# A change to a kernel

A Trainium2 kernel in raw Bass. Each change is traced through the code before it is run; then its result is given, and at the end why.

## The inputs

From the reference program:

~~~python
kernel_name = 'mk_hybrid_d1_jaxref_r8_484a71'
~~~

The reference program's inputs, by name, type and shape:

~~~text
L0_attn_a_x: float32 [4, 256, 512]
L0_attn_a_w_attn: float32 [1536, 512]
L0_attn_a_w_proj: float32 [512, 512]
L0_attn_a_adapter_wte: float32 [10, 512]
L0_attn_a_gating: float32 [1]
L0_attn_b_in_proj_w: float32 [18560, 512]
L0_attn_b_conv_w: float32 [10240, 1, 4]
L0_attn_b_conv_b: float32 [10240]
L0_attn_b_dt_bias: float32 [128]
L0_attn_b_A_log: float32 [128]
L0_attn_b_D: float32 [128]
L0_attn_b_norm_w: float32 [8192]
L0_attn_b_out_w: float32 [512, 8192]
L0_ffn_weight: float32 [512, 512]
L0_ffn_bias: float32 [512]
L0_ffn_centroids: float32 [64, 512]
L0_ffn_assignments: int32 [512]
~~~

## The kernel

This version passes the check below. Parts that the changes do not touch are left out, as marked.

~~~python
from contextlib import ExitStack
import numpy as np
import concourse.bass as bass
from concourse import mybir
F32 = mybir.dt.float32
F32R = mybir.dt.float32r
BF16 = mybir.dt.bfloat16
I32 = mybir.dt.int32
ALU = mybir.AluOpType
ACT = mybir.ActivationFunctionType
AX = mybir.AxisListType
P = 128
B, T, C = 4, 256, 512
ROWS = B * T
NT = ROWS // P
KT = C // P
EPS = 1e-5
MASKED = -1e30
HEADS, HD = 32, 16
SLOT = 32
HG = HEADS // 4
NPRE = 10
PG = 4
NCL = 64
THRESHOLD = 0.01
TEMPERATURE = 0.1
MH, MP, MN, MG, MK = 128, 64, 128, 8, 4
PAIRS = MH // 2 // MG
NXT = MH * MP // P
GHEADS = MH // MG
BLK = 3 * P
GS = MH * MP // MG
def at_least(engine, semaphore, value):
    if isinstance(value, int) and value <= 0:
        return
    engine.wait_ge(semaphore, value)
def layernorm_stats(nc, dve, x, t, stats, mv, s, base):
    dve.bn_stats(stats[:, t, :], x[:, t, :]).then_inc(s["stat"], 1)
    dve.wait_ge(s["stat"], 2 * (base + t) + 1)
    dve.bn_aggr(mv[:, t, :], stats[:, t, :]).then_inc(s["stat"], 1)
def layernorm_rstd(pool, t, mv, mhalf, s, base):
    pool.wait_ge(s["stat"], 2 * (base + t + 1))
# ... lines 43 to 48 stand in the diff
    ln = Shared()
    n = NT if full else 2
    ln.n = n
    ln.stats = ctx.enter_context(nc.sbuf_tensor(tag + "_stats", [P, NT, 6], F32))
    ln.mv = ctx.enter_context(nc.sbuf_tensor(tag + "_mv", [P, NT, 2], F32))
    ln.xn = ctx.enter_context(nc.sbuf_tensor(tag + "_xn", [P, 2, C], F32))
# ... lines 55 to 70 stand in the diff
        for k in range(KT):
            last = pe.transpose(sh.ps[:, ln.bank0 + t % 2, k * P:(k + 1) * P],
                                ln.xn[:, t % 2, k * P:(k + 1) * P], sh.ident[:, :])
        last.then_inc(ln.s["turned"], 1)
    def place(t):
        return slice((t % ln.n) * P, (t % ln.n + 1) * P)
    def psum(t):
        return sh.ps[:, ln.bank0 + t % 2, :].rearrange("p (k c) -> p k c", k=KT)
    def hi_act(act, t):
        act.wait_ge(ln.s["turned"], t + 1)
        act.copy(ln.hi[:, :, place(t)], psum(t)).then_inc(ln.s["hi"], 1)
    def lo_dve(dve, t):
# ... lines 83 to 89 stand in the diff
    for k in range(tiles):
        (lh, ll), (rh, rl) = lhs(k), rhs(k)
        pe.matmul(out, lh, rh, start=(k == 0), stop=False)
        pe.matmul(out, lh, rl, start=False, stop=False)
        last = pe.matmul(out, ll, rh, start=False, stop=(k == tiles - 1))
    return last
def setup(nc, sh, block, x_in):
    made, xin = sh.sem("setup_made"), sh.x_arrived
    @block.sync
    def _(sp):
        for t in range(NT):
            sp.dma_start(sh.x[:, t, :], x_in[t * P:(t + 1) * P, :]).then_inc(xin[t], 16)
    @block.gpsimd
    def _(pool):
        pool.memset(sh.mhalf[:, :], -0.5).then_inc(made, 1)
        pool.memset(sh.ident[:, :], 0.0).then_inc(made, 1)
        pool.memset(sh.zeros[:, :], 0.0).then_inc(made, 1)
        pool.wait_ge(made, 3)
        pool.affine_select(out=sh.ident[:, :], in_=sh.ident[:, :], compare_op=ALU.not_equal, fill=1.0,
                           base=0, pattern=[[-1, P]], channel_multiplier=1).then_inc(made, 1)
        pool.affine_select(out=sh.mask_qk[:, :], in_=sh.zeros[:, :], compare_op=ALU.is_ge, fill=MASKED,
                           base=0, pattern=[[-1, P]], channel_multiplier=1).then_inc(made, 1)
        pool.affine_select(out=sh.mask_kq[:, :], in_=sh.zeros[:, :], compare_op=ALU.is_ge, fill=MASKED,
                           base=0, pattern=[[1, P]], channel_multiplier=-1).then_inc(made, 1)
        pool.wait_ge(made, 4)
        pool.tensor_copy(sh.ident16[:, :], sh.ident[:, :]).then_inc(made, 1)
        pool.wait_ge(made, 7)
def build_attention(nc, sh, ins):
    with ExitStack() as ctx:
        def sb(name, shape, dt=F32):
            return ctx.enter_context(nc.sbuf_tensor("att_" + name, shape, dt))
        sem = lambda name: sh.sem("att_" + name)
        ps, x = sh.ps, sh.x
        q_rows = sb("q_rows", [P, NT, HEADS, SLOT])
        kT = sb("kT", [P, HG, ROWS])
        v = sb("v", [P, NT, HEADS, SLOT])
        a_bd = sb("a_bd", [P, HG, 4 * NPRE])
        av_bd = sb("av_bd", [8 * NPRE, PG, 8, HD])
        gate = sb("gate", [P, 1])
        made, misc = sem("made"), sem("misc_in")
        inner = ExitStack()
        def isb(name, shape, dt=F32):
            return inner.enter_context(nc.sbuf_tensor("att_" + name, shape, dt))
        with inner:
            ln = build_layernorm(nc, sh, inner, "ln1", 6, False)
            NRAW = 2
            wq_raw = isb("w_raw", [P, NRAW, C])
            wq_hi, wq_lo = isb("w_hi", [P, 3, KT, C], F32R), isb("w_lo", [P, 3, KT, C], F32R)
            cos, sin = isb("cos", [P, 2, HD]), isb("sin", [P, 2, HD])
            k_rows = isb("k_rows", [P, 2, HEADS, SLOT])
            rot = isb("rot", [P, 2, HEADS, HD])
            pre_raw = isb("pre_raw", [P, KT, P])
            pre_hi, pre_lo = isb("pre_hi", [P, KT, P], F32R), isb("pre_lo", [P, KT, P], F32R)
            ak_rows = isb("ak_rows", [NPRE, HEADS, SLOT])
            av_rows = isb("av_rows", [NPRE, HEADS, HD])
            w_in = [sem(f"w_in{i}") for i in range(NRAW)]
            w_hi_done, w_lo_done = sem("w_hi_done"), sem("w_lo_done")
            pre_done = sem("pre_done")
            proj, rope1, rope2, v_done = sem("proj"), sem("rope1"), sem("rope2"), sem("v_done")
            k_turned, k_out = sem("k_turned"), sem("k_out")
            ad, ad_rows, ad_turned, ad_k, ad_v = (sem("ad"), sem("ad_rows"), sem("ad_turned"), sem("ad_k"),
                                                  sem("ad_v"))
            block = inner.enter_context(nc.Block())
            chunks = [(c, k) for c in range(3) for k in range(KT)]
            @block.sync
            def _(sp):
                for n, (c, k) in enumerate(chunks):
                    at_least(sp, w_lo_done, n - NRAW + 1)
                    sp.dma_start(wq_raw[:, n % NRAW, :], ins["w_attn_T"][k * P:(k + 1) * P, c * C:(c + 1) * C])\
                      .then_inc(w_in[n % NRAW], 16)
                sp.wait_ge(made, 7)
                sp.wait_ge(ad_rows, 2)
                for s in range(8):
                    sp.dma_start(av_bd[s * NPRE:(s + 1) * NPRE, :, s, :],
                                 av_rows[:, s:HEADS:8, :]).then_inc(ad_v, 16)
                sp.wait_ge(ad_v, 8 * 16)
            @block.gpsimd
            def _(pool):
                pool.memset(pre_raw[:, :, :], 0.0).then_inc(made, 1)
                pool.memset(q_rows[:, :, :, HD:SLOT], 0.0).then_inc(made, 1)
                pool.memset(k_rows[:, :, :, HD:SLOT], 0.0).then_inc(made, 1)
                pool.memset(v[:, :, :, HD:SLOT], 0.0).then_inc(made, 1)
                pool.memset(ak_rows[:, :, :], 0.0).then_inc(made, 1)
                pool.memset(a_bd[:, :, :], 0.0).then_inc(made, 1)
                pool.memset(av_bd[:, :, :, :], 0.0).then_inc(made, 1)
                pool.wait_ge(made, 4)
                pool.memset(k_rows[:, :, :, HD:HD + 1], 1.0).then_inc(made, 1)
                pool.memset(v[:, :, :, HD:HD + 1], 1.0).then_inc(made, 1)
                for n, (c, k) in enumerate(chunks):
                    if k == 0 and c < 2:
                        ln.rstd_pool(pool, c)
                    pool.wait_ge(w_hi_done, n + 1)
                    pool.tensor_tensor(wq_lo[:, c, k, :], wq_raw[:, n % NRAW, :], wq_hi[:, c, k, :].bitcast(F32),
                                       ALU.subtract).then_inc(w_lo_done, 1)
                for t in range(2, NT):
                    ln.rstd_pool(pool, t)
                pool.wait_ge(misc, 16 * 4)
                pool.tensor_copy(pre_hi[:, :, :], pre_raw[:, :, :]).then_inc(pre_done, 1)
                pool.wait_ge(pre_done, 1)
                pool.tensor_tensor(pre_lo[:, :, :], pre_raw[:, :, :], pre_hi[:, :, :].bitcast(F32),
                                   ALU.subtract).then_inc(pre_done, 1)
            @block.scalar
            def _(act):
                act.dma_start(cos[:, :, :], ins["cos"]).then_inc(misc, 16)
                act.dma_start(sin[:, :, :], ins["sin"]).then_inc(misc, 16)
                act.wait_ge(made, 1)
                act.dma_start(pre_raw[:, :, 0:NPRE], ins["prefix_T"]).then_inc(misc, 16)
                act.dma_start(gate[:, :], ins["gating"].partition_broadcast(P)).then_inc(misc, 16)
                def split_hi(n):
                    c, k = chunks[n]
                    act.wait_ge(w_in[n % NRAW], 16 * (n // NRAW + 1))
                    act.copy(wq_hi[:, c, k, :], wq_raw[:, n % NRAW, :]).then_inc(w_hi_done, 1)
                def v_out(t):
                    act.wait_ge(proj, 3 * t + 3)
                    act.copy(v[:, t, :, 0:HD], ps[:, (3 * t + 2) % 4, :].rearrange("p (h d) -> p h d", d=HD))\
                       .then_inc(v_done, 1)
                def k_turn_out(t):
                    for half in range(2):
# ... lines 208 to 216 stand in the diff
                for t in range(NT):
# ... lines 218 to 223 stand in the diff
                k_turn_out(NT - 1)
                act.wait_ge(ad, 2)
                act.copy(ak_rows[:, :, 0:HD], ps[0:NPRE, 0, :].rearrange("p (h d) -> p h d", d=HD))\
                   .then_inc(ad_rows, 1)
                act.copy(av_rows[:, :, :], ps[0:NPRE, 1, :].rearrange("p (h d) -> p h d", d=HD))\
                   .then_inc(ad_rows, 1)
                act.wait_ge(ad_turned, 1)
                for s in range(4):
                    act.copy(a_bd[32 * s:32 * s + 32, :, s * NPRE:(s + 1) * NPRE],
                             ps[32 * s:32 * s + 32, 2, 0:HG * NPRE].rearrange("p (g a) -> p g a", a=NPRE))\
                       .then_inc(ad_k, 1)
            @block.vector
            def _(dve):
                def rope(t, which, out):
                    n = 2 * t + which
                    bank = (3 * t + which) % 4
                    src = ps[:, bank, :].rearrange("p (h d) -> p h d", d=HD)
                    co = cos[:, t % 2, :].unsqueeze(1).broadcast_to([P, HEADS, HD])
                    sn = sin[:, t % 2, :].unsqueeze(1).broadcast_to([P, HEADS, HD])
                    dve.wait_ge(proj, 3 * t + which + 1)
                    sc = 0.25 if which == 0 else 1.0
                    dve.scalar_tensor_tensor(out=rot[:, which, :, 0:HD // 2], in0=src[:, :, HD // 2:HD], scalar=-sc,
                                             in1=sn[:, :, 0:HD // 2], op0=ALU.mult, op1=ALU.mult)
                    dve.scalar_tensor_tensor(out=rot[:, which, :, HD // 2:HD], in0=src[:, :, 0:HD // 2], scalar=sc,
                                             in1=sn[:, :, HD // 2:HD], op0=ALU.mult, op1=ALU.mult)
                    dve.scalar_tensor_tensor(out=out, in0=src, scalar=sc, in1=co, op0=ALU.mult, op1=ALU.mult)\
# ... lines 250 to 268 stand in the diff
                    rope(t, 1, k_rows[:, t % 2, :, 0:HD])
            @block.tensor
            def _(pe):
                def project(t):
                    for c in range(3):
                        n = 3 * t + c
                        if t == 0:
                            pe.wait_ge(w_lo_done, KT * (c + 1))
                        if n >= 4:
                            ot, oc = (n - 4) // 3, (n - 4) % 3
                            if oc == 2:
                                pe.wait_ge(v_done, ot + 1)
                            else:
                                pe.wait_ge(rope1, 2 * ot + oc + 1)
                        if c == 0:
                            pe.wait_ge(ln.s["lo"], t + 1)
                        three_pass(pe, ps[:, n % 4, :],
                                   lambda k: (ln.hi[:, k, ln.place(t)], ln.lo[:, k, ln.place(t)]),
                                   lambda k: (wq_hi[:, c, k, :], wq_lo[:, c, k, :])).then_inc(proj, 1)
                def turn_k(t):
                    pe.wait_ge(rope2, 2 * t + 2)
                    for half in range(2):
                        at_least(pe, k_out, 2 * (t - 1) + half + 1)
                        for g in range(4):
                            hg = 4 * half + g
                            last = pe.transpose(ps[:, 4 + half, g * P:(g + 1) * P],
                                                k_rows[:, t % 2, 4 * hg:4 * hg + 4, :], sh.ident[:, :])
                        last.then_inc(k_turned, 1)
                ln.turn_pe(pe, 0)
                for t in range(NT):
                    if t + 1 < NT:
                        ln.turn_pe(pe, t + 1)
                    project(t)
                    if t:
                        turn_k(t - 1)
                turn_k(NT - 1)
                pe.wait_ge(pre_done, 2)
                pe.wait_ge(rope2, 2 * NT)
                pe.wait_ge(v_done, NT)
                for c in range(2):
                    three_pass(pe, ps[:, c, :], lambda k: (pre_hi[:, k, :], pre_lo[:, k, :]),
# ... lines 310 to 326 left out
        with ExitStack() as inner:
# ... lines 328 to 333 left out
            def _(act):
                for n in range(4 * B):
                    b = n // 4
                    if n % 4 == 0:
                        at_least(act, scored, HG * HALVES * (b - 1))
# ... lines 339 to 343 left out
            def _(dve):
# ... lines 345 to 352 left out
            def _(pe):
                def turn_batch(b):
                    for n in range(4 * b, 4 * b + 4):
                        at_least(pe, q_out, n - 1)
                        turn_q(pe, n // 2, n % 2, ps[:, 6 + n % 2, :]).then_inc(q_turned, 1)
                turn_batch(0)
                for u, (b, hg, half) in enumerate(units):
# ... lines 360 to 362 left out
                    at_least(pe, maxed, u - 2)
# ... lines 364 to 424 left out
        def _(sp):
            for k in range(KT):
                at_least(sp, wp_lo, k - 1)
                sp.dma_start(w_raw[:, k % 2, :], ins["w_proj_T"][k * P:(k + 1) * P, :]).then_inc(wp_in[k], 16)
        @block.gpsimd
        def _(pool):
            for k in range(KT):
# ... lines 432 to 434 left out
                pool.tensor_tensor(w_lo[:, k, :], w_raw[:, k % 2, :], w_hi[:, k, :].bitcast(F32), ALU.subtract)\
                    .then_inc(wp_lo, 1)
        @block.scalar
        def _(act):
            for i in range(n_steps):
                if i < NI:
                    act.wait_ge(scored2, i + 1)
                    at_least(act, pv, i - 1)
                    act.activation(probs[:, i % 2, :, :], ps[:, 0:4, 0:BLK], ACT.Exp).then_inc(exped, 1)
                for stage, t in side.get(i, []):
                    if stage == "a_scores":
                        act.wait_ge(aux_free, first_use[(stage, t)] + 1)
                        act.activation(ea[:, t % 2, :, :], ea[:, t % 2, :, :], ACT.Exp,
                                       scale=4.0 / float(np.sqrt(np.float32(C)))).then_inc(a_exp, 1)
        @block.vector
        def _(dve):
            def bank(n):
                return ps[:, 6 + n % 2, :]
            def run(stage, t):
# ... lines 454 to 459 left out
                elif stage == "a_scores":
# ... lines 461 to 463 left out
                    dve.tensor_tensor(ea[:, t % 2, :, :], sc,
                                      am[:, t % 2, :].unsqueeze(2).broadcast_to([P, HEADS, NPRE]),
                                      ALU.subtract).then_inc(aux_free, 1)
                elif stage == "a_turn":
# ... lines 468 to 473 left out
                    dve.tensor_scalar(asum[:, t % 2, :], asum[:, t % 2, :], gate[:, 0:1], None, ALU.mult)\
                       .then_inc(a_sum, 1)
                elif stage == "a_values":
                    dve.wait_ge(a_sum, 3 * t + 3)
                    dve.tensor_tensor(ya[:, t % 3, :, :], bank(n).rearrange("p (h d) -> p h d", d=HD),
                                      asum[:, t % 2, :].unsqueeze(2).broadcast_to([P, HEADS, HD]),
                                      ALU.mult).then_inc(aux_free, 1)
                elif stage == "y_turn":
# ... lines 482 to 487 left out
                    for half in range(2):
                        dve.tensor_tensor(y[:, t % 2, hs[half], :], half_of[half][:, :, 0:HD],
                                          rsum[:, t % 2, hs[half]].unsqueeze(2).broadcast_to([P, 16, HD]),
                                          ALU.mult).then_inc(aux_free, 1)
# ... lines 492 to 494 left out
                elif stage == "y_turn2":
# ... lines 496 to 498 left out
                    dve.tensor_tensor(y_lo[:, t % 2, :, :], src, y_hi[:, t % 2, :, :].bitcast(F32), ALU.subtract)\
# ... lines 500 to 512 left out
        def _(pe):
            def scores(i):
# ... lines 515 to 517 left out
                at_least(pe, exped, i)
# ... lines 519 to 529 left out
            def values(i):
                b, hg = i // HG, i % HG
                pe.wait_ge(exped, i + 1)
                at_least(pe, pv_out, i - 1)
# ... lines 534 to 539 left out
            def run(stage, t):
# ... lines 541 to 553 left out
                for part in range(uses[stage]):
                    at_least(pe, aux_free, n + part - 1)
# ... lines 556 to 591 left out
def build_ffn(nc, sh, ins, tag):
    with ExitStack() as ctx:
        def sb(name, shape, dt=F32):
            return ctx.enter_context(nc.sbuf_tensor(f"{tag}_{name}", shape, dt))
        sem = lambda name: sh.sem(f"{tag}_{name}")
        ps, x = sh.ps, sh.x
        ln = build_layernorm(nc, sh, ctx, tag + "_ln", 6, True)
# ... lines 599 to 602 left out
        bias = sb("bias", [P, C])
        assigned, assigned_f = sb("assigned", [NCL, C], I32), sb("assigned_f", [NCL, C])
        cluster_id = sb("cluster_id", [NCL, 1])
        one_hot = sb("one_hot", [NCL, C], BF16)
        logits_T = sb("logits_T", [NCL, ROWS])
        prob = sb("prob", [P, NT, NCL])
        row = sb("row", [P, 4, NT])
        best = sb("best", [P, NCL])
        best_c = sb("best_c", [NCL, 1])
        chosen = sb("chosen", [NCL, P], BF16)
        mask, bias_m = sb("mask", [P, C]), sb("bias_m", [P, C])
        part = sb("part", [P, 2, C])
        w_in, c_in, misc = sem("w_in"), sem("c_in"), sem("misc_in")
        made, w_hi_done, w_lo_done, c_done = sem("made"), sem("w_hi_done"), sem("w_lo_done"), sem("c_done")
        hot, logits, logits_out, turned = sem("hot"), sem("logits"), sem("logits_out"), sem("turned")
        sm, ex, best_T, mask_ps, masked = sem("sm"), sem("exp"), sem("best_T"), sem("mask_ps"), sem("masked")
        dense, dense_read, summed = sem("dense"), sem("dense_read"), sem("summed")
        BANKS = [3, 4, 5, 0, 1]
        block = ctx.enter_context(nc.Block())
        @block.sync
        def _(sp):
            sp.wait_ge(made, 1)
            sp.dma_start(c_raw[:, :, 0:NCL], ins["centroids_T"]).then_inc(c_in, 16)
            sp.dma_start(w_raw[:, :, :], ins["w_ffn_T"].rearrange("(k p) n -> p k n", p=P)).then_inc(w_in, 16)
            sp.dma_start(assigned[:, :], ins["assignments"].partition_broadcast(NCL)).then_inc(misc, 16)
            sp.dma_start(bias[:, :], ins["ffn_bias"].partition_broadcast(P)).then_inc(misc, 16)
        @block.gpsimd
        def _(pool):
            pool.memset(c_raw[:, :, :], 0.0).then_inc(made, 1)
            pool.iota(cluster_id[:, :], pattern=[[0, 1]], base=0, channel_multiplier=1,
                      allow_small_or_imprecise_dtypes=True).then_inc(made, 1)
            for t in range(2):
                ln.rstd_pool(pool, t)
            pool.wait_ge(c_in, 16)
            pool.tensor_copy(c_hi[:, :, :], c_raw[:, :, :]).then_inc(c_done, 1)
            pool.wait_ge(c_done, 1)
            pool.tensor_tensor(c_lo[:, :, :], c_raw[:, :, :], c_hi[:, :, :].bitcast(F32), ALU.subtract)\
                .then_inc(c_done, 1)
            for t in range(2, NT):
                ln.rstd_pool(pool, t)
            for k in range(KT):
                pool.wait_ge(w_hi_done, k + 1)
                pool.tensor_tensor(w_lo[:, k, :], w_raw[:, k, :], w_hi[:, k, :].bitcast(F32), ALU.subtract)\
# ... lines 646 to 652 stand in the diff
                    act.copy(w_hi[:, t - NT + KT, :], w_raw[:, t - NT + KT, :]).then_inc(w_hi_done, 1)
            for half in range(2):
                act.wait_ge(logits, half + 1)
                act.copy(logits_T[:, half * 512:(half + 1) * 512], ps[0:NCL, half, :]).then_inc(logits_out, 1)
            act.wait_ge(sm, 2)
            act.activation(prob[:, :, :], prob[:, :, :], ACT.Exp, scale=1.0 / TEMPERATURE).then_inc(ex, 1)
# ... lines 659 to 671 stand in the diff
            dve.wait_ge(hot, 1)
            dve.tensor_scalar(one_hot[:, :], assigned_f[:, :], cluster_id[:, 0:1], None, ALU.is_equal)\
                .then_inc(hot, 1)
            lg = ps[:, 2, :].rearrange("p (t c) -> p t c", c=NCL)
            def wide(a):
                return a.unsqueeze(2).broadcast_to([P, NT, NCL])
            dve.wait_ge(turned, 1)
            dve.tensor_reduce(row[:, 0, :], lg, AX.X, ALU.max).then_inc(sm, 1)
            dve.wait_ge(sm, 1)
            dve.tensor_tensor(prob[:, :, :], lg, wide(row[:, 0, :]), ALU.subtract).then_inc(sm, 1)
            dve.wait_ge(ex, 1)
            dve.tensor_reduce(row[:, 1, :], prob[:, :, :], AX.X, ALU.add).then_inc(sm, 1)
            dve.wait_ge(sm, 3)
            dve.reciprocal(row[:, 2, :], row[:, 1, :]).then_inc(sm, 1)
            dve.wait_ge(sm, 4)
            dve.tensor_tensor(prob[:, :, :], prob[:, :, :], wide(row[:, 2, :]), ALU.mult).then_inc(sm, 1)
            dve.wait_ge(sm, 5)
            dve.tensor_reduce(best[:, :], prob[:, :, :].rearrange("p t c -> p c t"), AX.X, ALU.max).then_inc(sm, 1)
            dve.tensor_reduce(row[:, 0, :], prob[:, :, :], AX.X, ALU.max).then_inc(sm, 1)
            dve.wait_ge(sm, 7)
            dve.tensor_scalar(row[:, 3, :], row[:, 0, :], THRESHOLD, None, ALU.is_gt).then_inc(sm, 1)
            dve.wait_ge(best_T, 1)
            dve.tensor_reduce(best_c[:, :], ps[0:NCL, 6, 0:P], AX.X, ALU.max).then_inc(sm, 1)
            dve.wait_ge(sm, 9)
            dve.tensor_scalar(chosen[:, :], sh.zeros[0:NCL, :], best_c[:, 0:1], THRESHOLD, ALU.add, ALU.is_gt)\
                .then_inc(sm, 1)
            dve.wait_ge(mask_ps, 1)
            dve.tensor_copy(mask[:, :], ps[:, 7, :]).then_inc(masked, 1)
            dve.wait_ge(masked, 1)
            dve.tensor_tensor(bias_m[:, :], mask[:, :], bias[:, :], ALU.mult).then_inc(masked, 1)
            dve.wait_ge(masked, 2)
            for t in range(NT):
                hit = row[:, 3, t:t + 1]
                dve.wait_ge(dense, t + 1)
                dve.scalar_tensor_tensor(out=part[:, t % 2, :], in0=ps[:, BANKS[t % 5], :], scalar=hit,
                                         in1=mask[:, :], op0=ALU.mult, op1=ALU.mult).then_inc(dense_read, 1)
                dve.scalar_tensor_tensor(out=x[:, t, :], in0=bias_m[:, :], scalar=hit, in1=x[:, t, :],
                                         op0=ALU.mult, op1=ALU.add).then_inc(summed, 1)
                dve.wait_ge(dense_read, t + 1)
                dve.wait_ge(summed, t + 1)
                dve.tensor_tensor(x[:, t, :], x[:, t, :], part[:, t % 2, :], ALU.add)
        @block.tensor
        def _(pe):
            def cluster_logits(half):
                pe.wait_ge(ln.s["lo"], 4 * half + 4)
# ... lines 717 to 719 left out
                three_pass(pe, ps[:, half, :], lambda k: (c_hi[:, k, :], c_lo[:, k, :]),
                           lambda k: (ln.hi[:, k, cols], ln.lo[:, k, cols])).then_inc(logits, 1)
            def dense_rows(t):
# ... lines 723 to 726 left out
                at_least(pe, dense_read, t - 4)
                three_pass(pe, ps[:, BANKS[t % 5], :],
                           lambda k: (ln.hi[:, k, t * P:(t + 1) * P], ln.lo[:, k, t * P:(t + 1) * P]),
# ... lines 730 to 739 left out
            last.then_inc(turned, 1)
# ... lines 741 to 769 left out
def build_mixer(nc, sh, ins):
    with ExitStack() as ctx:
        def sb(name, shape, dt=F32):
            return ctx.enter_context(nc.sbuf_tensor("mix_" + name, shape, dt))
        sem = lambda name: sh.sem("mix_" + name)
# ... lines 775 to 785 left out
        with ExitStack() as inner:
            def isb(name, shape, dt=F32):
                return inner.enter_context(nc.sbuf_tensor("mdt_" + name, shape, dt))
            ln = build_layernorm(nc, sh, inner, "mln", 6, True, (xnT_hi, xnT_lo))
            w_raw, w_hi, w_lo = isb("dt_raw", [P, KT, P]), isb("dt_hi", [P, KT, P], F32R), isb("dt_lo", [P, KT, P], F32R)
            head = isb("head", [MH, 3])
            z, e, s1, w2, pl = (isb(n, [MH, ROWS]) for n in ("z", "e", "s1", "w2", "poly"))
            dt, da, cum, ones = (isb(n, [MH, ROWS]) for n in ("dt", "da", "cum", "ones"))
            parts = isb("parts", [MH, 3, ROWS], BF16)
            made, w_in, c_in, w_done = sem("dt_made"), sem("dt_w_in"), sem("dt_c_in"), sem("dt_w_done")
            proj, step, ex, split, moved = (sem("dt_proj"), sem("dt_step"), sem("dt_exp"), sem("dt_split"),
                                            sem("dt_moved"))
            turned, read = sem("dt_turned"), sem("dt_read")
            block = inner.enter_context(nc.Block())
            @block.sync
            def _(sp):
                sp.dma_start(w_raw[:, :, :].rearrange("p k c -> p (k c)"), w_stream[0, :, :]).then_inc(w_in, 16)
                sp.dma_start(head[:, 0:1], ins["dt_bias"].unsqueeze(1)).then_inc(c_in, 16)
                sp.dma_start(head[:, 1:2], ins["A_log"].unsqueeze(1)).then_inc(c_in, 16)
                sp.dma_start(consts[:, :, :], ins["consts"]).then_inc(c_in, 16)
                sp.dma_start(lead_w[:, :], ins["lead_w"]).then_inc(c_in, 16)
                sp.dma_start(norm_w[:, :, :], ins["norm_w"]).then_inc(c_in, 16)
                sp.wait_ge(c_in, 5 * 16)
                for part in range(3):
                    sp.wait_ge(split, (1, 3, 5)[part])
                    sp.dma_start(cum_parts[part, :, :], parts[:, part, :]).then_inc(moved, 16)
                sp.wait_ge(moved, 3 * 16)
            @block.gpsimd
            def _(pool):
                pool.memset(sel[:, :, :], 0.0).then_inc(made, 1)
                pool.memset(ones[:, :], 1.0).then_inc(made, 1)
                pool.wait_ge(w_in, 16)
                pool.tensor_copy(w_hi[:, :, :], w_raw[:, :, :]).then_inc(w_done, 1)
                pool.wait_ge(w_done, 1)
                pool.tensor_tensor(w_lo[:, :, :], w_raw[:, :, :], w_hi[:, :, :].bitcast(F32), ALU.subtract)\
                    .then_inc(w_done, 1)
                for t in range(NT):
                    ln.rstd_pool(pool, t)
                for part in range(3):
                    pool.wait_ge(made, 2 + part)
                    pool.affine_select(out=sel[:, :, :], in_=sel[:, :, :], compare_op=ALU.not_equal, fill=1.0,
                                       base=-part * GHEADS, pattern=[[-1, GHEADS], [0, P]], channel_multiplier=1)\
# ... lines 828 to 834 stand in the diff
                act.wait_ge(step, 3)
                act.activation(e[:, :], e[:, :], ACT.Exp).then_inc(ex, 1)
# ... lines 837 to 849 stand in the diff
                    instruction.then_inc(step, 1)
                    dve.wait_ge(step, nstep[0])
                dve.wait_ge(c_in, 5 * 16)
                for half in range(2):
                    dve.wait_ge(proj, half + 1)
                    chained(dve.tensor_scalar(z[:, half * 512:(half + 1) * 512], ps[:, half, :], head[:, 0:1], None,
                                              ALU.add))
                chained(dve.scalar_tensor_tensor(out=e[:, :], in0=z[:, :], scalar=-1.0, in1=z[:, :], op0=ALU.mult,
                                                 op1=ALU.min))
                dve.wait_ge(ex, 2)
                chained(dve.tensor_scalar(s1[:, :], e[:, :], 2.0, None, ALU.add))
                chained(dve.reciprocal(s1[:, :], s1[:, :]))
                chained(dve.tensor_tensor(s1[:, :], s1[:, :], e[:, :], ALU.mult))
                chained(dve.tensor_tensor(w2[:, :], s1[:, :], s1[:, :], ALU.mult))
                chained(dve.tensor_scalar(pl[:, :], w2[:, :], 1.0 / 15.0, None, ALU.mult))
                for n in (13, 11, 9, 7, 5, 3):
                    chained(dve.scalar_tensor_tensor(out=pl[:, :], in0=pl[:, :], scalar=1.0 / n, in1=w2[:, :],
                                                     op0=ALU.add, op1=ALU.mult))
                chained(dve.scalar_tensor_tensor(out=pl[:, :], in0=pl[:, :], scalar=1.0, in1=s1[:, :], op0=ALU.add,
                                                 op1=ALU.mult))
                chained(dve.tensor_scalar(z[:, :], z[:, :], 0.0, None, ALU.max))
                chained(dve.scalar_tensor_tensor(out=dt[:, :], in0=pl[:, :], scalar=2.0, in1=z[:, :], op0=ALU.mult,
                                                 op1=ALU.add))
                chained(dve.tensor_scalar(da[:, :], dt[:, :], head[:, 2:3], -1.0, ALU.mult, ALU.mult))
                dve.wait_ge(made, 2)
                for b in range(B):
                    tb = slice(b * T, (b + 1) * T)
                    chained(dve.tensor_tensor_scan(cum[:, tb], ones[:, tb], da[:, tb], 0.0, ALU.mult, ALU.add))
                dve.tensor_copy(parts[:, 0, :], cum[:, :]).then_inc(split, 1)
                dve.wait_ge(split, 1)
                dve.tensor_tensor(e[:, :], cum[:, :], parts[:, 0, :], ALU.subtract).then_inc(split, 1)
                dve.wait_ge(split, 2)
                dve.tensor_copy(parts[:, 1, :], e[:, :]).then_inc(split, 1)
                dve.wait_ge(split, 3)
                dve.tensor_tensor(s1[:, :], e[:, :], parts[:, 1, :], ALU.subtract).then_inc(split, 1)
                dve.wait_ge(split, 4)
                dve.tensor_copy(parts[:, 2, :], s1[:, :]).then_inc(split, 1)
                for n in range(4):
                    dve.wait_ge(turned, n + 1)
                    dst, scale = ((dt_rows, 1.0), (ncum_rows, -1.0))[n // 2]
                    dve.tensor_scalar(dst[:, 4 * (n % 2):4 * (n % 2) + 4, :],
                                      ps[:, 2 + n, :].rearrange("p (t h) -> p t h", h=MH), scale, None, ALU.mult)
            @block.tensor
            def _(pe):
# ... lines 894 to 896 left out
                for half in range(2):
                    pe.wait_ge(ln.s["lo"], 4 * half + 4)
# ... lines 899 to 902 left out
                for n in range(4):
# ... lines 904 to 909 left out
                    last.then_inc(turned, 1)
# ... lines 911 to 929 left out
        rstd = sb("rstd", [P, NT])
# ... lines 931 to 977 left out
        def _(sp):
            def load_w(n, at):
                at_least(sp, w_lo_done, n - RAW)
                sp.dma_start(w_raw[:, at % RAW, :], w_stream[bass.ds(n, 1), :, :]).then_inc(w_arrived[at % RAW], 16)
            def load_wo(g, k):
                at_least(sp, wo_lo_done, PAIRS * g + k - 1)
                sp.dma_start(wo_raw[:, k % 2, :], wo_stream[bass.ds(PAIRS * g + k, 1), :, :])\
                    .then_inc(wo_arrived[k % 2], 16)
            def body(g, first, last):
                at_least(sp, spread, GHEADS * g)
# ... lines 988 to 1001 left out
        def _(pool):
            def split_w(n, at, uses):
# ... lines 1004 to 1008 left out
                pool.tensor_tensor(w_hi[:, at % 2, :, :], raw, one, ALU.mult).then_inc(w_hi_done, 1)
                pool.wait_ge(w_hi_done, n)
                pool.tensor_tensor(w_lo[:, at % 2, :, :], raw, w_hi[:, at % 2, :, :].bitcast(F32),
                                   ALU.subtract).then_inc(w_lo_done, 1)
# ... lines 1013 to 1016 left out
            def wo_low(g, k):
                pool.wait_ge(wo_hi_done, PAIRS * g + k + 1)
                pool.tensor_tensor(wo_lo[:, k % 4, :], wo_raw[:, k % 2, :], wo_hi[:, k % 4, :].bitcast(F32),
                                   ALU.subtract).then_inc(wo_lo_done, 1)
            def gate_pair(g, k):
                pair = PAIRS * g + k
                for half in range(2):
# ... lines 1024 to 1026 left out
                    pool.tensor_tensor(gated[:, k % 2, cols], xT[:, k % 2, cols], gated[:, k % 2, cols], ALU.mult)\
                        .then_inc(y_gated, 1)
                for half in range(2):
                    cols = slice(half * 512, (half + 1) * 512)
                    pool.wait_ge(g_hi_done, 2 * pair + half + 1)
                    pool.tensor_tensor(g_lo[:, k % 4, cols], gated[:, k % 2, cols],
                                       g_hi[:, k % 4, cols].bitcast(F32), ALU.subtract).then_inc(g_lo_done, 1)
# ... lines 1034 to 1037 left out
            def group_rstd(g, at):
                pool.wait_ge(aux_free, at)
                pool.tensor_tensor(rstd[:, :], rstd[:, :], sh.mhalf[:, 0:1].broadcast_to([P, NT]), ALU.pow)\
# ... lines 1041 to 1067 left out
        def _(act):
            def tap0(n_prod, dst, w, bias, half):
                act.wait_ge(projected, 2 * (n_prod - 1) + half + 1)
                act.activation(dst[:, half * 512:(half + 1) * 512], ps[:, half, :], ACT.Identity,
                               scale=w, bias=bias).then_inc(tapped, 1)
# ... lines 1073 to 1082 left out
            def exps(g, k, a, batches):
# ... lines 1084 to 1086 left out
                for b in batches:
                    last = act.activation(decay[:, a, b, 2 * P:BLK],
                                          ps[:, 2 + b // 2, (b % 2) * T + P:(b % 2 + 1) * T],
                                          ACT.Exp, bias=cur_ncum[:, 2 * b, hc:hc + 1])
                    for i in range(2):
                        diag = decay[:, a, b, i * P:(i + 1) * P]
                        last = act.activation(diag, diag, ACT.Exp, bias=cur_ncum[:, 2 * b + i, hc:hc + 1])
                if batches[-1] == B - 1:
                    last.then_inc(exped, 1)
            def scale_wo(g, k, first):
# ... lines 1097 to 1101 left out
                act.activation(raw, raw, ACT.Identity, scale=cur_norm[:, k:k + 1]).then_inc(wo_scaled, 1)
                act.wait_ge(wo_scaled, n)
                act.activation(wo_hi[:, k % 4, :], raw, ACT.Identity).then_inc(wo_hi_done, 1)
            def high(g, k, first):
                if not (first and k < 4):
                    act.wait_ge(aux, slots_free(g, k))
                for half in range(2):
                    cols = slice(half * 512, (half + 1) * 512)
                    act.wait_ge(y_gated, 2 * (PAIRS * g + k) + half + 1)
                    act.activation(g_hi[:, k % 4, cols], gated[:, k % 2, cols], ACT.Identity).then_inc(g_hi_done, 1)
            def squares_of(g, k, g_next):
                act.wait_ge(y_gated, 2 * (PAIRS * g + k + 1))
                if k:
                    at_least(act, summed, (PAIRS - 1) * g + k - 1)
# ... lines 1116 to 1122 left out
            def body(g, first, last):
                act.wait_ge(cur_ready, g + 1)
                for k in range(PAIRS):
                    has_next = not (last and k == PAIRS - 1)
                    buf = (k + 1) % 2
                    if has_next:
                        w, bias = cur_conv(("x", k + 1))
                        tap = lambda half: tap0(n_product(g, ("x", k + 1)), xT[:, buf, :], w, bias, half)
# ... lines 1131 to 1153 left out
                if not last:
                    for kind, dst in (("b", bT), ("c", cT)):
                        w, bias = cur_conv((kind, 0))
                        for half in range(2):
                            tap0(n_product(g, (kind, 0)), dst, w, bias, half)
# ... lines 1159 to 1172 left out
        def _(dve):
            def conv_taps(n_cv, dst, w, half):
# ... lines 1175 to 1177 left out
                for shift in range(1, MK):
                    done = 6 * n_cv + 3 * half + shift
                    if shift > 1:
                        dve.wait_ge(convolved, done - 1)
                    dve.scalar_tensor_tensor(out=d[:, :, shift:T], in0=src[:, :, 0:T - shift],
                                             scalar=w[:, MK - 1 - shift:MK - shift], in1=d[:, :, shift:T],
                                             op0=ALU.mult, op1=ALU.add).then_inc(convolved, 1)
            def scale_x(before, first_head):
                for half in range(2):
                    dve.wait_ge(aux, before + half + 1)
                    dtb = dt_rows[:, 4 * half:4 * half + 4, bass.ds(first_head, 2)]
                    dve.tensor_tensor(x_dt[:, 4 * half:4 * half + 4, :].rearrange("p t (h c) -> p t h c", c=MP),
                                      aux_bank(half).rearrange("p (t h c) -> p t h c", t=4, c=MP),
                                      dtb.unsqueeze(3).broadcast_to([P, 4, 2, MP]), ALU.mult).then_inc(aux_free, 1)
# ... lines 1192 to 1194 left out
            def causal(g, k, a, first):
                head = GHEADS * g + 2 * k + a
                dve.wait_ge(spread, head + 1)
                at_least(dve, y_done, 2 * (PAIRS * g + k))
# ... lines 1199 to 1204 left out
            def mix(g, k, a):
                head = GHEADS * g + 2 * k + a
                dve.wait_ge(exped, head + 1)
                dve.tensor_tensor(decay[:, a, :, :], decay[:, a, :, :], cb[:, :, :], ALU.mult).then_inc(mixed, 1)
# ... lines 1209 to 1221 left out
            def variance(before):
                for half in range(2):
                    dve.wait_ge(aux, before + half + 1)
                    dve.tensor_scalar(rstd[:, 4 * half:4 * half + 4], aux_bank(half)[:, 0:4],
                                      1.0 / GS, EPS, ALU.mult, ALU.add).then_inc(aux_free, 1)
            def add_to_x(g, half, taken):
                dve.wait_ge(rstd_done, g + 1)
                dve.wait_ge(aux_free, taken)
                for t in range(4 * half, 4 * half + 4):
                    last = dve.scalar_tensor_tensor(out=x[:, t, :], in0=u[:, t, :], scalar=rstd[:, t:t + 1],
                                                    in1=x[:, t, :], op0=ALU.mult, op1=ALU.add)
                last.then_inc(u_read, 1)
            def body(g, first, last):
# ... lines 1235 to 1242 left out
                for k in range(PAIRS):
# ... lines 1244 to 1271 left out
                    for half in range(2):
                        dve.wait_ge(y_done, 2 * pair + half + 1)
                        cols = slice(half * 512, (half + 1) * 512)
                        dve.scalar_tensor_tensor(out=xT[:, k % 2, cols], in0=xT[:, k % 2, cols],
                                                 scalar=cur[:, d_col:d_col + 1], in1=ps[:, 4 + half, :],
                                                 op0=ALU.mult, op1=ALU.add).then_inc(y_skip, 1)
# ... lines 1278 to 1294 left out
        def _(pe):
# ... lines 1296 to 1310 left out
            def spread_cum(g, k, a, first):
# ... lines 1312 to 1314 left out
                at_least(pe, exped, head)
# ... lines 1316 to 1319 left out
            def turn_x(uses, conv, buf):
                pe.wait_ge(silu_x, conv + 1)
                for half in range(2):
                    at_least(pe, aux_free, uses + half - 1)
# ... lines 1324 to 1351 left out
            def y_of_pair(g, k, first):
                pair = PAIRS * g + k
                at_least(pe, y_skip, 2 * pair)
# ... lines 1355 to 1370 left out
            def b_dot_c(g):
                pe.wait_ge(silu_x, n_conv(g, CONVS[0]))
                for b in range(B):
                    at_least(pe, aux_free, n_aux(g, ("cb", b)) - 1)
# ... lines 1375 to 1422 left out
def build(nc, ins, out):
    with ExitStack() as ctx:
        sh = Shared()
        sh.enter = ctx.enter_context
        sh.held = []
        def sem(name):
            sh.held.append(nc.alloc_semaphore(name=name))
            return sh.held[-1]
        sh.sem = sem
        sb = lambda name, shape, dt=F32: ctx.enter_context(nc.sbuf_tensor(name, shape, dt))
        sh.ps = ctx.enter_context(nc.psum_tensor("ps", [P, 8, 512], F32))
        sh.x = sb("x", [P, NT, C])
        sh.ident, sh.ident16 = sb("ident", [P, P]), sb("ident16", [P, P], BF16)
        sh.zeros = sb("zeros", [P, P], BF16)
        sh.mask_qk, sh.mask_kq = sb("mask_qk", [P, P], BF16), sb("mask_kq", [P, P], BF16)
        sh.mhalf = sb("minus_half", [P, 1])
        sh.x_arrived = [sh.sem(f"x_arrived{t}") for t in range(NT)]
# ... lines 1440 to 1446 left out
        with nc.Block() as block:
            stored = sh.sem("stored")
            @block.sync
            def _(sp):
# ... lines 1451 to 1459 left out
def mixer_arrays(a):
    tiles = a["L0_attn_b_in_proj_w"].reshape(-1, P, KT, P).transpose(0, 3, 2, 1)
    taps = a["L0_attn_b_conv_w"].reshape(-1, P, MK)
    bias = a["L0_attn_b_conv_b"].reshape(-1, P)
# ... lines 1464 to 1466 left out
    columns = lambda tiles_: np.concatenate([taps[t] for t in tiles_] + [bias[t][:, None] for t in tiles_], axis=1)
# ... lines 1468 to 1511 left out
~~~

## The check

Each version is built for the chip and then run in the instruction-level simulator with its race detector on. The run must end, and the outputs must be finite and agree with the reference within bounds. A version can fail by a data race, a semaphore race, a deadlock, NaN or inf, wrong values, a read of memory that it has not written, or a refusal by the build. The simulator fills memory that was never written with NaN and refuses most reads of bytes that still belong to an earlier tile.

## Change 1, to the kernel above

~~~diff
--- before.py
+++ after.py
@@ -43,6 +43,8 @@
     pool.tensor_scalar(mv[:, t, 1:2], mv[:, t, 1:2], EPS, None, ALU.add).then_inc(s["veps"], 1)
     pool.wait_ge(s["veps"], base + t + 1)
     pool.tensor_tensor(mv[:, t, 1:2], mv[:, t, 1:2], mhalf[:, 0:1], ALU.pow).then_inc(s["rstd"], 1)
+    pool.wait_ge(s["rstd"], base + t + 1)
+    pool.tensor_scalar(mv[:, t, 0:1], mv[:, t, 0:1], mv[:, t, 1:2], -1.0, ALU.mult, ALU.mult).then_inc(s["shift"], 1)
 class Shared:
     pass
 def build_layernorm(nc, sh, ctx, tag, bank0, full, into=None):
@@ -55,16 +57,16 @@
     ln.hi, ln.lo = into or [ctx.enter_context(nc.sbuf_tensor(tag + name, [P, KT, n * P], F32R))
                             for name in ("_xnT_hi", "_xnT_lo")]
     ln.bank0 = bank0
-    ln.s = {k: sh.sem(f"{tag}_{k}") for k in ("stat", "veps", "rstd", "xn", "turned", "hi", "lo")}
+    ln.s = {k: sh.sem(f"{tag}_{k}") for k in ("stat", "veps", "rstd", "shift", "xn", "turned", "hi", "lo")}
     def stats_dve(dve, t):
         layernorm_stats(nc, dve, sh.x, t, ln.stats, ln.mv, ln.s, 0)
     def rstd_pool(pool, t):
         layernorm_rstd(pool, t, ln.mv, sh.mhalf, ln.s, 0)
-    def normalize_dve(dve, t):
-        dve.wait_ge(ln.s["rstd"], t + 1)
-        at_least(dve, ln.s["turned"], t - 1)
-        dve.tensor_scalar(ln.xn[:, t % 2, :], sh.x[:, t, :], ln.mv[:, t, 0:1], ln.mv[:, t, 1:2],
-                          ALU.subtract, ALU.mult).then_inc(ln.s["xn"], 1)
+    def normalize_act(act, t):
+        act.wait_ge(ln.s["shift"], t + 1)
+        at_least(act, ln.s["turned"], t - 1)
+        act.activation(ln.xn[:, t % 2, :], sh.x[:, t, :], ACT.Identity, scale=ln.mv[:, t, 1:2],
+                       bias=ln.mv[:, t, 0:1]).then_inc(ln.s["xn"], 1)
     def turn_pe(pe, t):
         pe.wait_ge(ln.s["xn"], t + 1)
         at_least(pe, ln.s["lo"], t - 1)
@@ -83,7 +85,7 @@
         dve.wait_ge(ln.s["hi"], t + 1)
         dve.tensor_tensor(ln.lo[:, :, place(t)], psum(t), ln.hi[:, :, place(t)].bitcast(F32),
                           ALU.subtract).then_inc(ln.s["lo"], 1)
-    ln.stats_dve, ln.rstd_pool, ln.normalize_dve = stats_dve, rstd_pool, normalize_dve
+    ln.stats_dve, ln.rstd_pool, ln.normalize_act = stats_dve, rstd_pool, normalize_act
     ln.turn_pe, ln.hi_act, ln.lo_dve, ln.place = turn_pe, hi_act, lo_dve, place
     return ln
 def three_pass(pe, out, lhs, rhs, tiles=KT):
@@ -208,9 +210,11 @@
                         act.wait_ge(k_turned, 2 * t + half + 1)
                         act.copy(kT[:, 4 * half:4 * half + 4, t * P:(t + 1) * P],
                                  ps[:, 4 + half, :].rearrange("p (g c) -> p g c", g=4)).then_inc(k_out, 1)
+                ln.normalize_act(act, 0)
                 split_hi(0)
                 split_hi(1)
                 ln.hi_act(act, 0)
+                ln.normalize_act(act, 1)
                 for n in range(2, len(chunks)):
                     split_hi(n)
                 act.wait_ge(made, 9)
@@ -218,6 +222,8 @@
                     if t + 1 < NT:
                         at_least(act, proj, 3 * t)
                         ln.hi_act(act, t + 1)
+                    if t + 2 < NT:
+                        ln.normalize_act(act, t + 2)
                     v_out(t)
                     if t:
                         k_turn_out(t - 1)
@@ -250,19 +256,18 @@
                        .then_inc(rope1, 1)
                     dve.wait_ge(rope1, n + 1)
                     dve.tensor_tensor(out, out, rot[:, which, :, :], ALU.add).then_inc(rope2, 1)
-                dve.wait_ge(sh.x_arrived[0], 16)
-                ln.stats_dve(dve, 0)
+                for t in range(2):
+                    dve.wait_ge(sh.x_arrived[t], 16)
+                    ln.stats_dve(dve, t)
                 for t in range(NT):
-                    if t + 1 < NT:
-                        dve.wait_ge(sh.x_arrived[t + 1], 16)
-                        ln.stats_dve(dve, t + 1)
+                    if t + 2 < NT:
+                        dve.wait_ge(sh.x_arrived[t + 2], 16)
+                        ln.stats_dve(dve, t + 2)
                     if t == 0:
-                        ln.normalize_dve(dve, 0)
                         ln.lo_dve(dve, 0)
                         dve.wait_ge(misc, 16 * 4)
                         dve.wait_ge(made, 9)
                     if t + 1 < NT:
-                        ln.normalize_dve(dve, t + 1)
                         ln.lo_dve(dve, t + 1)
                     rope(t, 0, q_rows[:, t, :, 0:HD])
                     at_least(dve, k_turned, 2 * (t - 1))
@@ -646,7 +651,10 @@
                     .then_inc(w_lo_done, 1)
         @block.scalar
         def _(act):
+            ln.normalize_act(act, 0)
             for t in range(NT):
+                if t + 1 < NT:
+                    ln.normalize_act(act, t + 1)
                 ln.hi_act(act, t)
                 if t >= NT - KT:
                     act.wait_ge(w_in, 16)
@@ -659,13 +667,11 @@
         @block.vector
         def _(dve):
             ln.stats_dve(dve, 0)
+            ln.stats_dve(dve, 1)
             for t in range(NT):
-                if t + 1 < NT:
-                    ln.stats_dve(dve, t + 1)
-                ln.normalize_dve(dve, t)
-                if t:
-                    ln.lo_dve(dve, t - 1)
-            ln.lo_dve(dve, NT - 1)
+                if t + 2 < NT:
+                    ln.stats_dve(dve, t + 2)
+                ln.lo_dve(dve, t)
             dve.wait_ge(misc, 32)
             dve.wait_ge(made, 2)
             dve.tensor_copy(assigned_f[:, :], assigned[:, :]).then_inc(hot, 1)
@@ -828,7 +834,10 @@
                         .then_inc(made, 1)
             @block.scalar
             def _(act):
+                ln.normalize_act(act, 0)
                 for t in range(NT):
+                    if t + 1 < NT:
+                        ln.normalize_act(act, t + 1)
                     ln.hi_act(act, t)
                 act.wait_ge(c_in, 5 * 16)
                 act.activation(head[:, 2:3], head[:, 1:2], ACT.Exp).then_inc(ex, 1)
@@ -837,13 +846,11 @@
             @block.vector
             def _(dve):
                 ln.stats_dve(dve, 0)
+                ln.stats_dve(dve, 1)
                 for t in range(NT):
-                    if t + 1 < NT:
-                        ln.stats_dve(dve, t + 1)
-                    ln.normalize_dve(dve, t)
-                    if t:
-                        ln.lo_dve(dve, t - 1)
-                ln.lo_dve(dve, NT - 1)
+                    if t + 2 < NT:
+                        ln.stats_dve(dve, t + 2)
+                    ln.lo_dve(dve, t)
                 nstep = [0]
                 def chained(instruction):
                     nstep[0] += 1
~~~

### Trace

**Step 1. The hunks in order.**
- `layernorm_rstd`: after the `pow`, Pool waits on `rstd`, overwrites `mv[:, t, 0:1]` with mean·rstd·(-1), and increments the new `shift`.
- `build_layernorm`: `shift` joins `ln.s`. `normalize_dve` becomes `normalize_act`, an Identity activation from `sh.x` to `ln.xn[:, t % 2, :]`, with `mv[:, t, 1:2]` as scale and `mv[:, t, 0:1]` as bias.
- Export line: the name changes.
- Attention scalar block, start: `normalize_act(0)` stands before `split_hi(0)`, and `normalize_act(1)` stands after `hi_act(0)` and before the `split_hi` loop from 2.
- Attention scalar block, loop: `normalize_act(t + 2)` stands after `hi_act(t + 1)`.
- Attention vector block: stats run two tiles ahead, and normalize is gone.
- FFN scalar and vector blocks: normalize moves to scalar one tile ahead, and stats run two ahead.
- Mixer scalar and vector blocks: the same as in the FFN.

**Step 2. Arithmetic and operands of the new pair.** The old form was (x − mean)·rstd. The new form is x·rstd + (−mean·rstd). Pool computes `mv0 * mv1 * -1.0`, which is that bias. Both are [P, 1] fp32 in SBUF, and GpSimd may read and write SBUF. The ScalarE page gives `func(scale * in + bias)` with [128,1] pointer operands, so the form is legal and the value agrees up to rounding.

**Step 3. Who writes the bytes that Pool and ACT read?** `mv[:, t, 0:1]` is written by `bn_aggr`, which carries the `stat` increment to 2(t+1). `layernorm_rstd` starts with `pool.wait_ge(s["stat"], 2 * (base + t + 1))`. The `pow` result is read only after `pool.wait_ge(s["rstd"], base + t + 1)`, and `rstd` has its increment on the `pow`. ACT waits for `shift` at t+1. ACT's read of `sh.x[:, t, :]` follows DMA, then `x_arrived[t]` on DVE, then `stat`, then Pool, then `shift`. The data are ordered along that chain.

**Step 4. Does the stats order keep its counts?** In attention, DVE runs stats 0 and 1 and then t+2. Each call waits for its own `2 * (base + t) + 1` after its `bn_stats`, and calls remain in the order 0, 1, 2, .... For t=0 the first wait is 1; for t=1 the count is 2 at least and the wait is 3, met only by that `bn_stats` once `bn_aggr(0)` and `bn_stats(1)` have both finished. This is the same sequence of increments as before, only issued earlier.

**Step 5. Attention start-up, ACT against Pool.** ACT now waits for Pool where it did not before. Can Pool always reach the instruction that ACT awaits?

ACT's order after its four DMAs is:
1. `ln.normalize_act(act, 0)`, waiting for `shift` ≥ 1.
2. `split_hi(0)`, making `w_hi_done` 1.
3. `split_hi(1)`, making `w_hi_done` 2.
4. `ln.hi_act(act, 0)`, waiting for `turned` ≥ 1.
5. `ln.normalize_act(act, 1)`, waiting for `shift` ≥ 2.
6. `split_hi(2)` and on.

Pool's order comes from `chunks = [(c, k) for c in range(3) for k in range(KT)]` with KT = 4. So n=0 is (0,0), n=1 is (0,1), n=2 is (0,2), n=3 is (0,3) and n=4 is (1,0). The loop holds `if k == 0 and c < 2: ln.rstd_pool(pool, c)`, then `pool.wait_ge(w_hi_done, n + 1)`:
- n=0: `rstd_pool(0)` makes `shift` 1. Then the wait for `w_hi_done` ≥ 1.
- n=1: the wait for `w_hi_done` ≥ 2.
- n=2: the wait for `w_hi_done` ≥ 3.
- n=3: the wait for `w_hi_done` ≥ 4.
- n=4: only here does `rstd_pool(1)` make `shift` 2.

Items 1 to 3 pass. At item 4, `turned` reaches 1 from `ln.turn_pe(pe, 0)`, which needs `xn` ≥ 1 and nothing from later work, so `hi_act(0)` goes through. ACT then stands at item 5 with `shift` = 1. Pool has finished n=0 and n=1 and stands at n=2 with `w_hi_done` = 2, needing 3. The third increment belongs to `split_hi(2)`, which follows item 5 on ACT's own in-order stream. Each waits for the other.

**Step 6. Is there another way out of the cycle?** `w_hi_done` of this block is incremented only by `split_hi`, which only ACT runs. `shift` of `ln1` is incremented only by `layernorm_rstd`, reached through `rstd_pool` on Pool; the second call is the one at n=4. `for t in range(2, NT)` comes later still. In the old code, `normalize_dve(1)` waited for `rstd` on DVE, so ACT reached `split_hi(2)` and `split_hi(3)` freely and Pool came to n=4. Moving the wait onto ACT closes the loop. The cycle depends on no timing.

**Step 7. Buffers before the stop.** `xn` has two slots. For t=0 and 1, `at_least(act, turned, t - 1)` waits for nothing, and both slots are fresh. PE transposes slot 0 only after `xn` ≥ 1. Bank 6 is read by `hi_act(0)` after `turned` 1, and `lo_dve(0)` follows `hi`. The old waits still order these accesses.

**Step 8. The later places, briefly.** In the attention loop, `normalize_act(t + 2)` needs `turned` ≥ t+1, already required by `hi_act`. Pool's `rstd_pool(2)` comes after all twelve chunks, and all `split_hi` calls precede that point on ACT, so there is no second cycle there. In the FFN, Pool's `rstd_pool` calls for all t precede its waits on `w_hi_done`; its `c_in` wait depends only on sync and `made`. ACT, one tile ahead, waits for `turned` ≥ t, which PE gives after `xn` t and `lo` of t−2; DVE supplies `lo` in order. In the mixer, the `rstd_pool` loop depends, of the other engines' counts, on `w_in` and `stat` only. Neither place stalls on the printed lines.

**Step 9. Build.** There is one extra semaphore per layernorm. The total is not printed in full, and 256 is the limit the Trainium skill overview states; a few more give no visible refusal. No buffer grows.

**Step 10. Weighing.** The operands, values and data order of the new pair hold. The attention start-up holds a certain circular wait: ACT for `shift` ≥ 2, and Pool for `w_hi_done` ≥ 3. It stands early in the first main block, and no race was found before it. The forecast is a deadlock.

Verdict before the run: it deadlocks (chance of passing: 2 in 100).

### Result

The version deadlocked.

~~~text
DeadlockException: Deadlock detected!
simulate(): machine quiescent with 48 timeline(s) still parked — deadlock:
  core 0 I-101: parked on SemWait { wait: SyncWait { sync_type: semaphore, id: 122, ant_name: Some("att_w_lo_done"), wait_mode: sem_ge_imm, wait_value: Some(3), wait_reg: None }, receive_overhead_ns: 0 }
  core 0 I-150: parked on SemWait { wait: SyncWait { sync_type: semaphore, id: 121, ant_name: Some("att_w_hi_done"), wait_mode: sem_ge_imm, wait_value: Some(3), wait_reg: None }, receive_overhead_ns: 35 }
  core 0 I-231: parked on SemWait { wait: SyncWait { sync_type: semaphore, id: 114, ant_name: Some("ln1_shift"), wait_mode: sem_ge_imm, wait_value: Some(2), wait_reg: None }, receive_overhead_ns: 8 }
[cut]
~~~

## Trying a fix

Step 5 found it: I-231 is ACT at `ln1_shift` ≥ 2, I-150 Pool at `att_w_hi_done` ≥ 3; I-101, SP's fifth chunk at `att_w_lo_done` ≥ 3, follows. The list is cut. Pool must supply shift 2 before chunk 2; moving `rstd_pool(1)` keeps ACT's early normalize.

~~~diff
--- before.py
+++ after.py
@@ -179,6 +179,6 @@
                 pool.memset(v[:, :, :, HD:HD + 1], 1.0).then_inc(made, 1)
                 for n, (c, k) in enumerate(chunks):
-                    if k == 0 and c < 2:
-                        ln.rstd_pool(pool, c)
+                    if n < 2:
+                        ln.rstd_pool(pool, n)
                     pool.wait_ge(w_hi_done, n + 1)
                     pool.tensor_tensor(wq_lo[:, c, k, :], wq_raw[:, n % NRAW, :], wq_hi[:, c, k, :].bitcast(F32),
~~~

Pool now makes `shift` 2 at n=1, after only `w_hi_done` 1 and `stat` 4. DVE reaches `stat` 4 from two arrivals of `x`, so ACT passes `normalize_act(1)` and reaches `split_hi(2)`. Calls for tiles 0 and 1 still occur once and in order, so no count changes. The FFN and mixer issue their calls before any such wait. What remains is a fault beyond the old stop, in the operand forms or left-out lines; that seems unlikely. Chance of passing: 88 in 100.

The patched version passed the check.

The run confirms that calling `rstd_pool(1)` at n=1 cures the circular wait with normalize still on ACT; the patched version was not run on a chip. Given up: on Pool, `wq_lo` of chunks 1 to 3 now follows tile 1's rstd and shift, and so waits for its statistics. The cause's "must" holds only with ACT's order kept: `normalize_act(1)` after `split_hi(3)` would also break the cycle. The forecast's "only" omits Pool's `made` ≥ 4 and its waits on `veps` and `rstd`, all counts that Pool itself raises. The FFN and mixer hunks were not tested alone.

## Why change 1 failed

The rule comes from the code's semaphores and its in-order instruction streams: a wait cannot be met when the increment it needs lies, on another stream, behind a wait for work that the first stream issues later. No timing enters, so a chip would hang too (not run).

Before the change the wait for the second tile's rstd sat on DVE, so ACT kept feeding `w_hi_done` and Pool reached n=4.

The trace in hindsight. Steps 5 and 6 decided it, and they hold. Step 4 is wrong that the count is at least 2 when DVE reaches the wait of tile 1: only 1 is assured there, since nothing on DVE waits for `bn_aggr(0)` before it. The wait for 3 still covers both instructions. The result of the change settles only the attention start-up. The reading in step 8 of the FFN and mixer found no stall, and the patched version passes with those parts unchanged; its account of PE there rested partly on left-out lines. Step 9 left the semaphore total open, and the build accepted it.

To carry over. When a wait moves to another engine's in-order stream, list what that stream produces after the new wait, and check that the engine which must satisfy it needs none of that first, directly or through another stream, with the loop trip worked out in numbers.
